# A change to a kernel

A Trainium2 kernel in raw Bass for eight cores. Each change is traced through the code before it is run; then its result is given, and at the end why.

## The inputs

From the reference program:

~~~python
kernel_name = 'mk_prb_d1_jaxref_r8_709e4a'
_drawn_inputs = setup_inputs
def setup_inputs(seed: int=0):
    np.random.seed(seed)
    _w = jnp.asarray
    def _L0_attn_setup():
        import jax, jax.numpy as jnp
        import numpy as np
        B, S, D = (4, 256, 256)
        H, HD = (16, 128)
        key = jax.random.key(seed)
        ks = jax.random.split(key, 5)
        sd = 1.0 / np.sqrt(D)
        return {'hidden_states': jax.random.normal(ks[0], (B, S, D), dtype=jnp.float32), 'Wq': jax.random.uniform(ks[1], (D, H * HD), jnp.float32, -sd, sd), 'Wk': jax.random.uniform(ks[2], (D, H * HD), jnp.float32, -sd, sd), 'Wv': jax.random.uniform(ks[3], (D, H * HD), jnp.float32, -sd, sd), 'Wo': jax.random.uniform(ks[4], (H * HD, D), jnp.float32, -sd, sd)}
    _L0_attn_in = _L0_attn_setup()
    def _L0_ffn_setup():
        import jax, jax.numpy as jnp
        import numpy as np
        HID = 256
        INTER = 1024
        NEXP = 8
        TOPK = 2
        EPS = 1e-05
        def _mock_fused_moe(x, selected_experts, routing_weights, expert_weight):
            y = jnp.einsum('bsh,hd->bsd', x, expert_weight)
            scale = routing_weights.sum(axis=-1, keepdims=True)
            return y * scale
        key = jax.random.key(seed)
        ks = jax.random.split(key, 6)
        s = lambda fan_in: 1.0 / np.sqrt(fan_in)
        return {'hidden_states': jax.random.normal(ks[0], (4, 512, HID), dtype=jnp.float32), 'gate_w': jax.random.uniform(ks[1], (HID, NEXP), jnp.float32, -s(HID), s(HID)), 'up_w': jax.random.uniform(ks[2], (HID, INTER), jnp.float32, -s(HID), s(HID)), 'down_w': jax.random.uniform(ks[3], (INTER, HID), jnp.float32, -s(INTER), s(INTER)), 'expert_weight': jax.random.normal(ks[4], (HID, HID), dtype=jnp.float32), 'ln_gamma': jnp.ones((HID,), jnp.float32), 'ln_beta': jnp.zeros((HID,), jnp.float32)}
    _L0_ffn_in = _L0_ffn_setup()
    _d = {'L0_attn_hidden_states': _L0_attn_in['hidden_states'], 'L0_attn_Wq': _L0_attn_in['Wq'], 'L0_attn_Wk': _L0_attn_in['Wk'], 'L0_attn_Wv': _L0_attn_in['Wv'], 'L0_attn_Wo': _L0_attn_in['Wo'], 'L0_ffn_gate_w': _L0_ffn_in['gate_w'], 'L0_ffn_up_w': _L0_ffn_in['up_w'], 'L0_ffn_down_w': _L0_ffn_in['down_w'], 'L0_ffn_expert_weight': _L0_ffn_in['expert_weight'], 'L0_ffn_ln_gamma': _L0_ffn_in['ln_gamma'], 'L0_ffn_ln_beta': _L0_ffn_in['ln_beta']}
    _x0 = _d['L0_attn_hidden_states']
    _d['L0_attn_hidden_states'] = jax.random.normal(jax.random.fold_in(jax.random.key(seed), 1), (4, 1024, 256), dtype=_x0.dtype)
    del _x0
    return _d
def setup_inputs(seed=0):
    import zlib
    import numpy as np
    out = dict(_drawn_inputs(seed))
    spreads = {'L0_ffn_ln_gamma': (1.0, 0.2), 'L0_ffn_ln_beta': (0.0, 0.1)}
    factors = {}
    for name, (base, spread) in spreads.items():
        noise = np.random.default_rng([zlib.crc32(name.encode()), seed]).standard_normal(out[name].shape)
        drawn = base * np.exp(spread * noise) if base else spread * noise
        out[name] = jnp.asarray(drawn.astype(out[name].dtype))
    for name, factor in factors.items():
        out[name] = (out[name] * factor).astype(out[name].dtype)
    return out
~~~

## The kernel

This version passes the check below. Parts that the changes do not touch are left out, as marked.

~~~python
from contextlib import ExitStack
import numpy as np
import concourse.bass as bass
import concourse.mybir as mybir
F32 = mybir.dt.float32
F32R = mybir.dt.float32r
I32 = mybir.dt.int32
ALU = mybir.AluOpType
ACT = mybir.ActivationFunctionType
CORES = 8
B, S, D = 4, 1024, 256
HEADS, P = 16, 128
INTER, EXPERTS = 1024, 8
BLOCK = 64
OWN = S // 2
KT = D // P
NT = S // P
QT = OWN // P
IT = INTER // P
GW = D + EXPERTS
PAIRS = HEADS // 2
SCALE = float(P) ** -0.5
EPS = 1e-5
MASKED = 1e30
RSQRT_GUESS = float(0x5F3759DF)
BANK = 512
SC = [0, 2]
OUT_BANK = 6
LAST_BANK = 0
TAIL = NT - 2
GROUP = 32
GROUPS = P // GROUP
WARM_UP = 44
WARM_AGAIN = 20
POOL_LO = tuple(range(TAIL))
SLOTS = QT * (QT + 1) // 2
FFN_BY = 2
PART_QK, PART_V, PART_O = (0, 1), 2, 3
EG, UP, DOWN = 4, 5, 6
PROLOGUE = [
# ... lines 41 to 59 left out
    ("flip", 2, 3, None),
]
PERIOD = [
    ("pv", -1, 5, None), ("pv", -1, 6, None), ("out", -1, 0, None), ("v", 1, 0, 1), ("part", 0, 0, None),
    ("scores", 2, 0, None), ("part", 0, 1, None), ("part", 0, 2, None), ("exp", 2, 0, None), ("scores", 2, 1, None),
    ("v", 1, 1, 3), ("flip", 2, 0, None), ("weights", 4, 0, None), ("weights", 2, 2, None), ("qk", 3, 0, 4), ("exp", 2, 1, None), ("wo", -1, 0, 7),
    ("pv", 0, 0, None), ("part", 0, 3, None), ("scores", 2, 2, None), ("qk", 3, 1, 5), ("pv", 0, 1, None), ("flip", 2, 1, None),
    ("part", 0, 4, None), ("part", 0, 5, None), ("exp", 2, 2, None), ("scores", 2, 3, None), ("fin", 0, 0, None),
    ("pv", 0, 2, None), ("flip", 2, 2, None), ("qk", 3, 2, 4), ("pv", 0, 3, None), ("exp", 2, 3, None), ("flip", 2, 3, None),
    ("pv", 0, 4, None), ("wo", -1, 1, 7), ("weights", 0, 3, None), ("add", 0, 0, None),
]
EPILOGUE = [
    ("part", -3, 0, None), ("scores", -1, 0, None), ("v", -1, 1, 3), ("scores", -1, 1, None), ("pv", -3, 0, None),
    ("exp", -1, 0, None), ("part", -3, 1, None), ("part", -3, 2, None), ("scores", -1, 2, None), ("part", -3, 3, None),
    ("wo", -4, 0, 5), ("pv", -3, 1, None), ("scores", -1, 3, None), ("pv", -3, 2, None), ("exp", -1, 1, None),
    ("exp", -1, 2, None), ("pv", -3, 3, None), ("part", -3, 4, None), ("part", -3, 5, None),
    ("v", -1, 2, 4), ("exp", -1, 3, None), ("pv", -3, 4, None), ("wo", -4, 1, 0), ("pv", -3, 5, None), ("pv", -3, 6, None),
    ("out", -3, 0, None), ("part", -2, 0, None), ("part", -2, 1, None), ("v", -1, 3, 4), ("part", -2, 2, None),
    ("turn", -1, 0, 7), ("wo", -3, 0, 3), ("part", -2, 3, None), ("pv", -2, 0, None), ("part", -2, 4, None), ("pv", -2, 1, None),
    ("part", -2, 5, None), ("pv", -2, 2, None), ("wo", -3, 1, 2), ("weights", -1, 3, None), ("part", -1, 0, 7), ("pv", -2, 3, None), ("pv", -2, 4, None),
    ("pv", -2, 5, None), ("pv", -2, 6, None), ("turn", -1, 1, 5), ("out", -2, 0, None), ("turn", -1, 2, 1), ("part", -1, 1, 5),
    ("turn", -1, 3, 4), ("turn", -1, 4, 3), ("pv", -1, 0, None), ("part", -1, 2, 1), ("wo", -2, 0, 2), ("part", -1, 3, 4),
    ("wo", -2, 1, 7), ("pv", -1, 1, None), ("pv", -1, 2, None), ("part", -1, 4, 3), ("turn", -1, 5, 2), ("turn", -1, 6, 1),
    ("pv", -1, 3, None), ("pv", -1, 4, None), ("part", -1, 5, 2), ("pv", -1, 5, None), ("part", -1, 6, 1), ("pv", -1, 6, None),
    ("out", -1, 0, None), ("out", -1, 1, None), ("wo", -1, 0, 2), ("wo", -1, 1, 5),
]
def all_steps():
    steps = []
    epilogue = [(kind, n + (PAIRS if kind in ("v", "weights") else HEADS), i, bank) for kind, n, i, bank in EPILOGUE]
    placed = {step[:3] for step in PROLOGUE + epilogue}
    for period in range(-6, HEADS + 3):
        for kind, ahead, i, bank in PERIOD:
            n = period + ahead
            if not 0 <= n < HEADS or (kind, n) == ("flip", HEADS - 1):
                continue
            if kind == "v":
                steps.append((kind, n // 2, 2 * (n % 2) + i, bank))
            elif kind == "fin":
                if n < QT // 2:
                    steps.append((kind, n, i, bank))
            elif kind == "add":
                if FFN_BY <= n < FFN_BY + QT:
                    steps.append((kind, n, n - FFN_BY, bank))
            elif kind == "weights":
                part = n % 2 if i == 0 else i
                if (i == 0 and n > 1) or (i == PART_V and n % 2 == 0 and n > 1) or (i == PART_O and n % 2 == 0):
                    steps.append((kind, n // 2, part, bank))
            else:
                steps.append((kind, n, i, bank))
    return PROLOGUE + [step for step in steps if step[:3] not in placed] + epilogue
STEPS = all_steps()
def layer_kernel(nc, x, x_own, w, up_w, down_w, eg_w, causal, gamma, beta, out):
    with ExitStack() as ctx:
        def sb(name, shape, dt=F32):
            return ctx.enter_context(nc.sbuf_tensor(name, shape, dt))
        def sem(name):
            return ctx.enter_context(nc.semaphore(name))
        xT_hi, xT_lo = (sb(f"xT_{h}", [P, KT, S], F32R) for h in ("hi", "lo"))
        xq_eg = sb("xq_eg_or_moved0", [P, 2 * KT * (OWN + GW)], F32R)
        xq_hi, xq_lo = (xq_eg[:, a:a + KT * OWN].rearrange("p (k n) -> p k n", k=KT) for a in (0, KT * OWN))
        eg_hi, eg_lo = (xq_eg[:, a:a + KT * GW].rearrange("p (k n) -> p k n", k=KT) for a in (2 * KT * OWN, 2 * KT * OWN + KT * GW))
        qk_hi, qk_lo = (sb(f"qk_{h}", [P, 2, OWN + S], F32R) for h in ("hi", "lo"))
        v0, v1 = sb("v0", [P, 2, NT * 2 * P], F32R), sb("v1_or_hidden", [P, 2, NT * 2 * P], F32R)
        v_hi, v_lo = ([v[:, h, :].rearrange("p (t c) -> p t c", t=NT) for v in (v0, v1)] for h in (0, 1))
# ... lines 124 to 127 left out
        oT_hi, oT_lo = up_pt[:, 6 * OWN:7 * OWN], up_pt[:, 7 * OWN:8 * OWN]
        v_tail = sb("v_tail_or_eg_raw", [P, 2, 2 * 2 * P])
        SEEN = (2 + 4 + 6 + 8) * P
# ... lines 131 to 133 left out
        w_hi, w_lo = (sb(f"w_{h}", [P, 4, 512], F32R) for h in ("hi", "lo"))
# ... lines 135 to 143 left out
        acc, y = xin[:, 0:QT, :], xin[:, QT:NT, :]
# ... lines 145 to 153 left out
        ps = ctx.enter_context(nc.psum_tensor("ps", [P, 8 * BANK], F32))
        def bank(b, lo=0, n=BANK):
            return ps[:, b * BANK + lo:b * BANK + lo + n]
        s_x = sem("x_loaded")
        s_eg, s_upraw, s_downraw = sem("eg_loaded"), sem("up_loaded"), sem("down_loaded")
        s_mask, s_gb, s_acc_x, s_out = sem("mask_loaded"), sem("gamma_beta_loaded"), sem("x_own_loaded"), sem("out_stored")
# ... lines 160 to 179 left out
        s_othi, s_otlo = sem("oT_hi_made"), sem("oT_lo_made")
        s_wo, s_acc = sem("wo_done"), sem("acc_added")
        def sc_cols(i):
            return ps[:, SC[i % 2] * BANK:SC[i % 2] * BANK + 2 * P * (i + 1)]
        def prob_at(i):
            lo = P * i * (i + 1)
            return prob[:, lo:lo + 2 * P * (i + 1)]
        def slot_of(g, t):
            return (0, 3, 5, 6)[g] + t
        def blocks_of(n, gs, t):
            tiles = blocks[n % 2][:, :].rearrange("p (b t j) -> p t b j", t=SLOTS, j=GROUP)
            return tiles[:, slice(slot_of(gs[0], t), slot_of(gs[-1], t) + 1, max(1, slot_of(gs[-1], t) - slot_of(gs[0], t))), :, :]
        def moved_of(n, kt):
            g = kt // 2
            first = slot_of(g, g)
            tile = moved[n % 2].rearrange("p (r a t j) -> p r a t j", r=2, t=SLOTS, j=GROUP)[:, kt % 2, :, first:first + QT - g, :]
            return tile.rearrange("p a t j -> p t a j")
        def move(n, m):
            a, b = divmod(m, GROUPS)
            source = blocks[n % 2][GROUP * a:GROUP * (a + 1), :].rearrange("p (r b w) -> p r b w", r=2, b=GROUPS)
            target = moved[n % 2][GROUP * b:GROUP * (b + 1), :].rearrange("p (r a w) -> p r a w", r=2, a=GROUPS)
            return target[:, :, a, :], source[:, :, b, :]
        def qk_out(h, u, parts):
            at = (u + 1) % 3 * OWN
            return parts[:, h % 2, at:at + OWN]
        def up_cols(t, i):
            return t[:, :, i * 2 * P:(i + 1) * 2 * P]
        def v_out(p, u, parts):
            return parts[p % 2][:, 2 * u:2 * u + 2, :].rearrange("p t c -> p (t c)")
        def parts(kt, lo):
            return [t[:, kt % 3, lo:OWN] for t in (pT_hi, pT_lo)]
        def by_slot(part):
            return part.rearrange("p (t a j) -> p t a j", a=GROUPS, j=GROUP)
        def lo_by_pool(n, kt):
            return kt in POOL_LO and n < HEADS - 2
        def lo_count(n, kt):
            return sum(lo_by_pool(h, k) == lo_by_pool(n, kt) for h in range(n + 1) for k in range(TAIL) if (h, k) <= (n, kt))
        def made_by(kind, n, i):
            where = next(step[3] for step in STEPS if step[:3] == (kind, n, i))
            before = STEPS[:[step[:3] for step in STEPS].index((kind, n, i)) + 1]
            return where, sum(step[0] == kind and step[1] == n and step[3] == where for step in before)
        def wait_moved(engine, n):
            engine.wait_ge(s_moved[n % 2], 16 * GROUPS * GROUPS * (n // 2 + 1))
        def out_piece(n, i):
            if n < HEADS - 1:
                return OUT_BANK, slice(0, OWN), TAIL
            return ((OUT_BANK, slice(0, OWN // 2), TAIL // 2), (LAST_BANK, slice(OWN // 2, OWN), TAIL))[i]
        def pv_count(n, kt):
            return (TAIL + 1) * n + kt + 1
        def deviations(engine, link, ts):
            r, t, u = rstd[:, ts], tmp[:, ts], tmp2[:, ts]
            def times_sum(dst, a, c, b):
                if engine is nc.vector:
                    return engine.scalar_tensor_tensor(out=dst, in0=a, scalar=c, in1=b, op0=ALU.add, op1=ALU.mult)
                link(engine.tensor_scalar(u, a, c, None, ALU.add))
                return engine.tensor_tensor(dst, u, b, ALU.mult)
            engine.tensor_scalar(halved[:, ts], moments[:, ts, 1], EPS, -0.5, ALU.add, ALU.mult)
            link(engine.tensor_scalar(shifted[:, ts], moments[:, ts, 1], EPS, None, ALU.add))
            link(engine.tensor_scalar(r.bitcast(I32), shifted[:, ts].bitcast(I32), -0.5, RSQRT_GUESS, ALU.mult, ALU.add))
            link(engine.tensor_tensor(t, r, halved[:, ts], ALU.mult))
            link(engine.tensor_tensor(t, t, r, ALU.mult))
            engine.tensor_scalar(halved[:, ts], halved[:, ts], 1.5 ** 3, None, ALU.mult)
            link(times_sum(shifted[:, ts], t, 5.0 / 3.0, t))
            link(times_sum(r, shifted[:, ts], 1.25, r))
            link(engine.tensor_tensor(t, r, halved[:, ts], ALU.mult))
            link(engine.tensor_tensor(t, t, r, ALU.mult))
            return times_sum(r, t, 1.5 ** 2, r)
        block = ctx.enter_context(nc.Block())
        @block.sync
        def _(sp):
            sp.dma_start(xin[:, :, :], x).then_inc(s_x, 16)
            sp.dma_start(w_raw[:, PART_V, :], w[0, PART_V]).then_inc(s_first[PART_V], 16)
            sp.dma_start(w_raw[:, 0, :], w[0, 0]).then_inc(s_first[0], 16)
            sp.dma_start(prob[:, 0:KT * INTER], up_w).then_inc(s_upraw, 16)
            sp.dma_start(eg_raw, eg_w).then_inc(s_eg, 16)
            sp.dma_start(w_raw[:, 1, :], w[0, 1]).then_inc(s_first[1], 16)
            sp.dma_start(down_raw, down_w).then_inc(s_downraw, 16)
            sp.dma_start(mask[:, S - 2 * P:S], causal).then_inc(s_mask, 16)
            sp.dma_start(w_raw[:, PART_O, :], w[0, PART_O]).then_inc(s_first[PART_O], 16)
            sp.dma_start(gb[:, 0, :], gamma.rearrange("(a d) -> a d", a=1).broadcast_to([P, D])).then_inc(s_gb, 16)
            sp.dma_start(gb[:, 1, :], beta.rearrange("(a d) -> a d", a=1).broadcast_to([P, D])).then_inc(s_gb, 16)
            for dst, src in ((xq_hi, xT_hi), (xq_lo, xT_lo)):
                sp.wait_ge(s_xtlo, QT)
                for k in range(KT):
                    own = src[:, k, :].rearrange("p (u o j) -> p u o j", o=2, j=BLOCK)[:, :, 0, :]
                    sp.dma_start(dst[:, k, :].rearrange("p (u j) -> p u j", j=BLOCK).bitcast(F32), own.bitcast(F32)).then_inc(s_xq, 16)
            sp.wait_ge(s_xt, QT)
            sp.dma_start(acc, x_own).then_inc(s_acc_x, 16)
            for n in range(HEADS - 1):
                sp.wait_ge(s_flip, 4 * n + 4)
                if n == 0:
                    sp.wait_ge(s_ex, QT)
                elif n == 1:
                    sp.wait_ge(s_dn, QT)
                else:
                    sp.wait_ge(s_pv, pv_count(n - 2, TAIL))
                for m in range(GROUPS * GROUPS):
                    sp.dma_start(*move(n, m)).then_inc(s_moved[n % 2], 16)
            for i in range(2):
                sp.wait_ge(s_acc, 2 * (HEADS - 1) + i + 1)
                sp.dma_start(out[:, 2 * i:2 * i + 2, :], acc[:, 2 * i:2 * i + 2, :]).then_inc(s_out, 16)
            sp.wait_ge(s_out, 2 * 16)
        @block.gpsimd
        def _(pool):
            links = [0]
            def link(ins, _=None):
                links[0] += 1
                ins.then_inc(s_pool, 1)
                pool.wait_ge(s_pool, links[0])
            def split_low(p, part):
                pool.wait_ge(s_whi[part], p + 1)
                low(w_lo[:, part, :], w_raw[:, part, :], w_hi[:, part, :]).then_inc(s_wlo[part], 1)
                next_raw(p, part)
            def next_raw(p, part):
                if p + 1 < PAIRS:
                    pool.wait_ge(s_wlo[part], p + 1)
                    pool.dma_start(w_raw[:, part, :], w[p + 1, part]).then_inc(s_raw[part], 16)
            def low(dst, raw, high):
                return pool.tensor_tensor(dst, raw, high.bitcast(F32), ALU.subtract)
            link(pool.memset(ident[:, :], 0.0))
            pool.affine_select(out=ident[:, :], in_=ident[:, :], compare_op=ALU.not_equal, fill=1.0, base=0,
                               pattern=[[-1, P]], channel_multiplier=1).then_inc(s_const, 1)
            link(pool.memset(mask[:, 0:S - 2 * P], 0.0))
            eg_flat = [t[:, :, :].rearrange("p k n -> p (k n)") for t in (eg_hi, eg_lo)]
            down_flat = [t[:, :, :].rearrange("p i n -> p (i n)") for t in (down_hi, down_lo)]
            for kind, n, i, where in STEPS:
                if kind == "split":
                    if n in (*PART_QK, PART_V, PART_O):
                        if where == "pool":
                            split_low(0, n)
                        else:
                            next_raw(0, n)
                    elif where != "pool":
                        continue
                    elif n == EG:
                        pool.wait_ge(s_eghi, 1)
                        low(eg_flat[1], eg_raw, eg_flat[0]).then_inc(s_eglo, 1)
                    elif n == UP:
                        pool.wait_ge(s_uphi, i + 1)
                        low(up_cols(up_lo, i), up_cols(up_raw, i), up_cols(up_hi, i)).then_inc(s_uplo_pool, 1)
                    elif n == DOWN:
                        pool.wait_ge(s_dnhi, 1)
                        low(down_flat[1], down_raw, down_flat[0]).then_inc(s_dnlo, 1)
                elif kind == "hid":
                    j, cols = 4 * n + i, slice(i * 512, (i + 1) * 512)
                    pool.wait_ge(s_hhi, j + 1)
                    low(hid_lo[:, cols], relu[:, 2 + j % 2, :], hid_hi[:, cols]).then_inc(s_hlo, 1)
                elif kind == "weights":
                    split_low(n, i)
                elif kind == "part" and lo_by_pool(n, i):
                    pool.wait_ge(s_pthi, TAIL * n + i + 1)
                    lo = P * (i // 2)
                    h, l = parts(i, lo)
                    low(by_slot(l), moved_of(n, i), by_slot(h)).then_inc(s_ptlo_pool, 1)
                elif kind == "fin" and n == QT // 2 - 1:
                    pool.wait_ge(s_moments, 2)
                    deviations(pool, link, slice(0, QT)).then_inc(s_rstd, 1)
                elif kind == "beta":
                    pool.wait_ge(s_gb, 32)
                    pool.wait_ge(s_acc_x, 16)
                    for t in range(QT):
                        pool.tensor_tensor(acc[:, t, :], acc[:, t, :], gb[:, 1, :], ALU.add).then_inc(s_beta, 1)
        @block.tensor
        def _(pe):
            free = {}
            def take(*banks):
                for b in banks:
                    if b in free:
                        pe.wait_ge(*free[b])
            def three(dst, w_parts, m_parts, first, final):
                for i, (a, c) in enumerate(((0, 1), (1, 0), (0, 0))):
                    mm = pe.matmul(dst, w_parts[a], m_parts[c], start=first and i == 0, stop=final and i == 2)
                return mm
            def own_x(k, lo=0, n=OWN):
                return [t[:, k, 2 * lo:2 * (lo + n)].rearrange("p (u o j) -> p u o j", o=2, j=BLOCK)[:, :, 0, :] for t in (xT_hi, xT_lo)]
            pe.wait_ge(s_const, 1)
# ... lines 356 to 360 left out
            for kind, n, i, where in STEPS:
                if kind == "xturn":
                    take(where)
                    for a in range(2):
                        by, count = made_by("scale", 0, 2 * i + a)
                        pe.wait_ge(s_xn if by == "dve" else s_xn_act, count)
                        for k in range(KT):
                            mm = pe.transpose(bank(where, (k * 2 + a) * P, P), xin[:, 2 * i + a, k * P:(k + 1) * P], ident[:, :])
                    mm.then_inc(s_xt, 1)
                    free[where] = (s_xtlo, i + 1)
                elif kind == "qk":
                    take(where)
                    pe.wait_ge(s_wlo[n % 2], n // 2 + 1)
                    if n == 0:
                        pe.wait_ge(s_xtlo, QT if i else QT // 2)
                    for k in range(KT):
                        at = ((i < 2) * KT + k) * P
                        m = own_x(k) if i == 2 else (xT_hi[:, k, i * BANK:(i + 1) * BANK], xT_lo[:, k, i * BANK:(i + 1) * BANK])
                        mm = three(bank(where), (w_hi[:, n % 2, at:at + P], w_lo[:, n % 2, at:at + P]), m, k == 0, k == KT - 1)
                    mm.then_inc(s_qk, 1)
                    free[where] = (s_qklo, 3 * n + i + 1)
                elif kind == "v":
# ... lines 383 to 386 left out
                    for a in range(2):
                        t = 2 * i + a
                        for k in range(KT):
                            cols = slice(k * 2 * P, (k + 1) * 2 * P)
                            mm = three(bank(where, a * 2 * P, 2 * P), (xT_hi[:, k, t * P:(t + 1) * P], xT_lo[:, k, t * P:(t + 1) * P]),
                                       (w_hi[:, PART_V, cols], w_lo[:, PART_V, cols]), k == 0, k == KT - 1)
                    mm.then_inc(s_v, 1)
                    free[where] = (s_vlo, 3 * n + i + 1) if i < 3 else (s_vtail, n + 1)
                elif kind == "expert":
# ... lines 396 to 398 left out
                    for k in range(KT):
                        mm = three(bank(where, 0, GW), (xq_hi[:, k, i * P:(i + 1) * P], xq_lo[:, k, i * P:(i + 1) * P]),
                                   (eg_hi[:, k, :], eg_lo[:, k, :]), k == 0, k == KT - 1)
                    mm.then_inc(s_ex, 1)
                    free[where] = (s_exread, i + 1)
                elif kind == "up":
                    take(where)
                    by, count = made_by("split", UP, i)
                    pe.wait_ge(s_uplo if by == "dve" else s_uplo_pool, count)
                    pe.wait_ge(s_xtlo, 2 * n + 2)
                    for a in range(2):
                        cols = slice((2 * i + a) * P, (2 * i + a + 1) * P)
                        for k in range(KT):
                            mm = three(bank(where, a * 2 * P, 2 * P), (up_hi[:, k, cols], up_lo[:, k, cols]), own_x(k, n * 2 * P, 2 * P),
                                       k == 0, k == KT - 1)
                    mm.then_inc(s_up, 1)
                    free[where] = (s_sq, 4 * n + i + 1)
                elif kind == "down":
# ... lines 417 to 419 left out
                    for it in range(IT):
                        at = it * 2 * P + (i % 2) * P
                        mm = three(bank(where, 0, D), (hid_hi[:, at:at + P], hid_lo[:, at:at + P]), (down_hi[:, it, :], down_lo[:, it, :]),
                                   it == 0, it == IT - 1)
                    mm.then_inc(s_dn, 1)
                    free[where] = (s_y, i + 1)
                elif kind == "scores":
                    pe.wait_ge(s_qklo, 3 * n + 3)
                    here = (SC[i % 2], SC[i % 2] + 1) if i >= 2 else (SC[i % 2],)
                    take(*here)
                    q = slice(i * P, (i + 1) * P)
                    width = 2 * P * (i + 1)
                    for lo in range(0, width, BANK):
                        hi = min(width, lo + BANK)
                        ks = slice(OWN + lo, OWN + hi)
                        mm = three(sc_cols(i)[:, lo:hi], (qk_hi[:, n % 2, q], qk_lo[:, n % 2, q]), (qk_hi[:, n % 2, ks], qk_lo[:, n % 2, ks]), True, True)
                    mm.then_inc(s_sc, 1)
                    for b in here:
                        free[b] = (s_exp, 4 * n + i + 1)
                elif kind == "turn":
                    take(where)
                    pe.wait_ge(s_exp, 4 * n + QT)
                    if i < TAIL:
                        for t in range(i // 2, QT):
                            mm = pe.transpose(bank(where, t * P, P), prob_at(t)[:, i * P:(i + 1) * P], ident[:, :])
                        free[where] = (s_ptlo, lo_count(n, i))
                    else:
                        for a in range(2):
                            mm = pe.transpose(bank(where, a * P, P), prob_at(QT - 1)[:, (i + a) * P:(i + a + 1) * P], ident[:, :])
                        free[where] = (s_tail, 1)
                    mm.then_inc(s_turned, 1)
                elif kind == "pv":
                    h = slice((n % 2) * P, (n % 2 + 1) * P)
                    last = n == HEADS - 1
                    if i == 0:
                        pe.wait_ge(s_vlo, 3 * (n // 2) + 3)
                        take(OUT_BANK, *([LAST_BANK] if last else []))
                    pieces = [(OUT_BANK, 0, OWN // 2), (LAST_BANK, OWN // 2, OWN)] if last else [(OUT_BANK, 0, OWN)]
                    if i < TAIL:
                        pe.wait_ge(s_ptlo_pool if lo_by_pool(n, i) else s_ptlo, lo_count(n, i))
                        for b, lo, hi in pieces:
                            lo = max(lo, BLOCK * i)
                            if lo < hi:
                                final = last and hi < OWN and BLOCK * (i + 1) == hi
                                m = [t[:, i % 3, lo:hi] for t in (pT_hi, pT_lo)]
                                mm = three(bank(b, lo, hi - lo), (v_hi[n // 2 % 2][:, i, h], v_lo[n // 2 % 2][:, i, h]), m, i == 0, final)
                    else:
                        pe.wait_ge(s_vtail, n // 2 + 1)
                        if last:
                            pe.wait_ge(s_tail, 1)
                        else:
                            wait_moved(pe, n)
                        for a in range(2):
                            v = v_tail[:, n // 2 % 2, a * 2 * P:(a + 1) * 2 * P]
                            queries = (2 - a) * BLOCK
                            seen = last_tail[:, (a + 1) * P - queries:(a + 1) * P] if last else moved_of(n, i + a)[:, 0, GROUPS - queries // GROUP:, :]
                            mm = pe.matmul(bank(pieces[-1][0], OWN - queries, queries), v[:, h], seen, start=False, stop=a == 1)
                    mm.then_inc(s_pv, 1)
                    free[OUT_BANK] = (s_otlo, n + 1)
                    if last:
                        free[LAST_BANK] = (s_otlo, n + 2)
                elif kind == "wo":
                    take(where)
                    if i == 0 or n == HEADS - 1:
                        pe.wait_ge(s_otlo, n + 1 + i)
                    pe.wait_ge(s_wlo[PART_O], n // 2 + 1)
                    for a in range(2):
                        t = 2 * i + a
                        cols = slice((n % 2) * D, (n % 2 + 1) * D)
                        mm = three(bank(where, a * D, D), (oT_hi[:, t * P:(t + 1) * P], oT_lo[:, t * P:(t + 1) * P]),
                                   (w_hi[:, PART_O, cols], w_lo[:, PART_O, cols]), True, True)
                    mm.then_inc(s_wo, 1)
                    free[where] = (s_acc, 2 * n + i + 1)
        @block.scalar
        def _(act):
            def hi(dst, src, scale=1.0):
                return act.activation(dst, src, ACT.Copy, scale=scale)
            for kind, n, i, where in STEPS:
                if kind == "split":
                    if n == EG:
                        act.wait_ge(s_eg, 16)
                        hi(eg_hi[:, :, :].rearrange("p k n -> p (k n)"), eg_raw).then_inc(s_eghi, 1)
                    elif n == UP:
                        act.wait_ge(s_upraw, 16)
                        hi(up_cols(up_hi, i), up_cols(up_raw, i)).then_inc(s_uphi, 1)
                    elif n == DOWN:
                        act.wait_ge(s_downraw, 16)
                        hi(down_hi[:, :, :], down_raw.rearrange("p (i n) -> p i n", i=IT)).then_inc(s_dnhi, 1)
                    else:
                        act.wait_ge(s_first[n], 16)
                        hi(w_hi[:, n, :], w_raw[:, n, :]).then_inc(s_whi[n], 1)
                elif kind == "weights":
                    if n == 0:
                        act.wait_ge(s_first[i], 16)
                    else:
                        act.wait_ge(s_raw[i], 16 * n)
                        if i in PART_QK:
                            act.wait_ge(s_qk, 3 * (2 * (n - 1) + i) + 3)
                        elif i == PART_V:
                            act.wait_ge(s_v, 4 * n)
                        else:
                            act.wait_ge(s_wo, 4 * n)
                    hi(w_hi[:, i, :], w_raw[:, i, :]).then_inc(s_whi[i], 1)
                elif kind == "xturn":
                    act.wait_ge(s_xt, i + 1)
                    hi(xT_hi[:, :, i * 2 * P:(i + 1) * 2 * P], bank(where).rearrange("p (k n) -> p k n", k=KT)).then_inc(s_xthi, 1)
                elif kind == "scale" and where == "act":
                    act.wait_ge(s_offset, 1)
                    act.activation(xin[:, i, :], xin[:, i, :], ACT.Identity, bias=offset[:, i:i + 1], scale=rstd[:, i:i + 1]).then_inc(s_xn_act, 1)
                elif kind == "qk":
                    act.wait_ge(s_qk, 3 * n + i + 1)
                    hi(qk_out(n, i, qk_hi), bank(where), -SCALE if i == 2 else 1.0).then_inc(s_qkhi, 1)
                elif kind == "v":
                    act.wait_ge(s_v, 4 * n + i + 1)
                    if n == 1:
                        act.wait_ge(s_dn, QT)
                    if i < 3:
                        hi(v_out(n, i, v_hi), bank(where)).then_inc(s_vhi, 1)
                    else:
                        if n == 0:
                            act.wait_ge(s_eglo, 1)
                        hi(v_tail[:, n % 2, :], bank(where)).then_inc(s_vtail, 1)
                elif kind == "up":
                    j = 4 * n + i
# ... lines 544 to 547 left out
                elif kind == "hid":
                    j = 4 * n + i
                    act.wait_ge(s_sq, j + 1)
                    if n == 1:
                        act.wait_ge(s_dn, 2)
                    hi(hid_hi[:, i * 512:(i + 1) * 512], relu[:, 2 + j % 2, :]).then_inc(s_hhi, 1)
                elif kind == "exp":
                    act.wait_ge(s_max, 4 * n + i + 1)
# ... lines 556 to 565 left out
                elif kind == "part":
# ... lines 567 to 572 left out
                    if i == TAIL:
                        wait_moved(act, n - 2)
                        hi(last_tail, bank(where, 0, 2 * P)).then_inc(s_tail, 1)
                        continue
                    if TAIL * n + i >= 3:
                        act.wait_ge(s_pv, pv_count(*divmod(TAIL * n + i - 3, TAIL)))
                    lo = P * (i // 2)
                    if n == HEADS - 1:
                        hi(parts(i, lo)[0], bank(where, lo, OWN - lo)).then_inc(s_pthi, 1)
                    else:
                        hi(by_slot(parts(i, lo)[0]), moved_of(n, i)).then_inc(s_pthi, 1)
                elif kind == "out":
                    b, cols, done = out_piece(n, i)
                    act.wait_ge(s_pv, pv_count(n, done))
                    hi(oT_hi[:, cols], bank(b)[:, cols]).then_inc(s_othi, 1)
        @block.vector
        def _(dve):
            links = [0]
            def link(ins):
                links[0] += 1
                ins.then_inc(s_dve, 1)
                dve.wait_ge(s_dve, links[0])
            def statistics(src, t):
                links[0] += 1
                dve.bn_stats(stats[:, t, :], src).then_inc(s_dve, 1)
            def take_moments(first, last):
                dve.wait_ge(s_dve, links[0])
                for t in range(first, last):
                    ins = dve.bn_aggr(moments[:, t, :], stats[:, t, :])
                ins.then_inc(s_moments, 1)
            for kind, n, i, where in STEPS:
                if kind == "norm":
# ... lines 605 to 608 left out
                    dve.wait_ge(s_moments, 1)
                    deviations(dve, link, slice(0, NT)).then_inc(s_rstd, 1)
                    dve.wait_ge(s_rstd, 1)
                    dve.scalar_tensor_tensor(out=offset[:, :], in0=moments[:, :, 0], scalar=-1.0, in1=rstd[:, :], op0=ALU.mult, op1=ALU.mult).then_inc(s_offset, 1)
                elif kind == "scale" and where == "dve":
                    dve.tensor_scalar(xin[:, i, :], xin[:, i, :], moments[:, i, 0:1], rstd[:, i:i + 1], ALU.subtract, ALU.mult).then_inc(s_xn, 1)
                elif kind == "split" and where == "dve":
                    if n == UP:
                        dve.wait_ge(s_uphi, i + 1)
                        dve.tensor_tensor(up_cols(up_lo, i), up_cols(up_raw, i), up_cols(up_hi, i).bitcast(F32), ALU.subtract).then_inc(s_uplo, 1)
                    elif n == EG:
                        dve.wait_ge(s_eghi, 1)
                        dve.tensor_tensor(eg_lo[:, :, :].rearrange("p k n -> p (k n)"), eg_raw, eg_hi[:, :, :].rearrange("p k n -> p (k n)").bitcast(F32),
                                          ALU.subtract).then_inc(s_eglo, 1)
                    else:
                        dve.wait_ge(s_whi[n], 1)
                        dve.tensor_tensor(w_lo[:, n, :], w_raw[:, n, :], w_hi[:, n, :].bitcast(F32), ALU.subtract).then_inc(s_wlo[n], 1)
                elif kind == "xturn":
                    cols = slice(i * 2 * P, (i + 1) * 2 * P)
                    dve.wait_ge(s_xthi, i + 1)
                    dve.tensor_tensor(xT_lo[:, :, cols], bank(where).rearrange("p (k n) -> p k n", k=KT), xT_hi[:, :, cols].bitcast(F32),
                                      ALU.subtract).then_inc(s_xtlo, 1)
                elif kind == "qk":
                    dve.wait_ge(s_qkhi, 3 * n + i + 1)
# ... lines 633 to 638 left out
                elif kind == "v":
                    if i < 3:
                        dve.wait_ge(s_vhi, 3 * n + i + 1)
                        dve.tensor_tensor(v_out(n, i, v_lo), bank(where), v_out(n, i, v_hi).bitcast(F32), ALU.subtract).then_inc(s_vlo, 1)
                elif kind == "expert":
                    dve.wait_ge(s_ex, i + 1)
# ... lines 645 to 665 left out
                elif kind == "add":
                    dve.wait_ge(s_rstd, 2)
                    dve.scalar_tensor_tensor(out=y[:, i, :], in0=y[:, i, :], scalar=moments[:, i, 0:1], in1=gb[:, 0, :],
                                             op0=ALU.subtract, op1=ALU.mult).then_inc(s_yn, 1)
                    dve.wait_ge(s_yn, i + 1)
                    dve.wait_ge(s_acc, 2 * n)
                    dve.scalar_tensor_tensor(out=acc[:, i, :], in0=y[:, i, :], scalar=rstd[:, i:i + 1], in1=acc[:, i, :],
                                             op0=ALU.mult, op1=ALU.add).then_inc(s_fin, 1)
                elif kind == "scores":
                    dve.wait_ge(s_sc, 4 * n + i + 1)
                    if n == 0 and i == 0:
                        dve.wait_ge(s_mask, 16)
                        dve.wait_ge(s_pool, 2)
                    at = 4 * (n % 4) + i
                    dve.tensor_tensor_reduce(out=sc_cols(i), in0=sc_cols(i), in1=mask[:, S - 2 * P * (i + 1):S], scale=1.0, scalar=MASKED,
                                             op0=ALU.add, op1=ALU.min, accum_out=neg_max[:, at:at + 1]).then_inc(s_max, 1)
                elif kind == "flip":
                    dve.wait_ge(s_exp, 4 * n + i + 1)
                    if n == 0:
                        dve.wait_ge(s_dnlo, 1)
                    elif n == 1:
                        dve.wait_ge(s_hlo, 8)
                    else:
                        dve.wait_ge(s_moved[n % 2], 16 * GROUPS * GROUPS * (n // 2))
                    for gs in [tuple(range(g, min(g + 2, i + 1))) for g in range(0, i + 1, 2)]:
                        keys = prob_at(i)[:, 2 * P * gs[0]:2 * P * (gs[-1] + 1)].rearrange("p (g b j) -> p g b j", g=len(gs), j=GROUP)
                        ins = dve.transpose(blocks_of(n, gs, i), keys)
                    ins.then_inc(s_flip, 1)
                elif kind == "part" and i < TAIL and not lo_by_pool(n, i):
                    lo = P * (i // 2)
                    h, l = parts(i, lo)
                    dve.wait_ge(s_pthi, TAIL * n + i + 1)
                    if n == HEADS - 1:
                        dve.tensor_tensor(l, bank(where, lo, OWN - lo), h.bitcast(F32), ALU.subtract).then_inc(s_ptlo, 1)
                        continue
                    dve.tensor_tensor(by_slot(l), moved_of(n, i), by_slot(h).bitcast(F32), ALU.subtract).then_inc(s_ptlo, 1)
                elif kind == "out":
                    four = slice(4 * (n % 4), 4 * (n % 4) + 4)
                    b, cols, _ = out_piece(n, i)
                    dve.wait_ge(s_othi, n + 1 + i)
                    dve.tensor_tensor(oT_lo[:, cols], bank(b)[:, cols], oT_hi[:, cols].bitcast(F32), ALU.subtract).then_inc(s_otlo, 1)
                    if i == 0:
                        dve.reciprocal(prob_rcp[:, four], prob_sum[:, four]).then_inc(s_rcp, 1)
                elif kind == "wo":
                    dve.wait_ge(s_rcp, n + 1)
                    if n == 0:
                        dve.wait_ge(s_beta, QT)
                    else:
                        dve.wait_ge(s_acc, 2 * (n - 1) + i + 1)
                    if FFN_BY <= n < FFN_BY + QT and (n - FFN_BY) // 2 == i:
                        dve.wait_ge(s_fin, n - FFN_BY + 1)
                    dve.wait_ge(s_wo, 2 * n + i + 1)
                    for a in range(2):
                        t = 2 * i + a
                        at = 4 * (n % 4) + t
                        ins = dve.scalar_tensor_tensor(out=acc[:, t, :], in0=bank(where, a * D, D), scalar=prob_rcp[:, at:at + 1],
                                                       in1=acc[:, t, :], op0=ALU.mult, op1=ALU.add)
                    ins.then_inc(s_acc, 1)
def causal_mask(parity):
    mask = np.zeros((2, BLOCK, 2, 2, BLOCK), np.float32)
    mask[0, :, 1] = MASKED
    for a in range(2):
        mask[a, :, a, 0, :][np.triu_indices(BLOCK, 1)] = MASKED
        if parity == 0:
            mask[a, :, a, 1, :] = MASKED
    return mask.reshape(P, 2 * P)
def build_program(nc, shapes):
    args = [nc.dram_tensor(name, shape, F32, kind="ExternalInput").ap() for name, shape in shapes]
    out = nc.dram_tensor("out", (P, QT, D), F32, kind="ExternalOutput").ap()
    layer_kernel(nc, *args, out)
def kernel(L0_attn_hidden_states, L0_attn_Wq, L0_attn_Wk, L0_attn_Wv, L0_attn_Wo, L0_ffn_gate_w, L0_ffn_up_w, L0_ffn_down_w,
           L0_ffn_expert_weight, L0_ffn_ln_gamma, L0_ffn_ln_beta):
    import concourse.bacc as bacc
    from concourse.bass_utils import run_bass_kernel_spmd
    def rows(a):
        return np.asarray(a).reshape(-1, P, a.shape[1]).transpose(1, 0, 2)
    def by_head(a):
        return rows(a).reshape(P, KT, HEADS, P).transpose(2, 0, 1, 3)
    q, k = (by_head(a).reshape(PAIRS, 2, P, KT * P) for a in (L0_attn_Wq, L0_attn_Wk))
    v = rows(L0_attn_Wv).reshape(P, KT, PAIRS, 2 * P).transpose(2, 0, 1, 3).reshape(PAIRS, 1, P, 512)
# ... lines 746 to 751 left out
    }
    x = np.asarray(L0_attn_hidden_states).reshape(B, NT, 2, BLOCK, D)
    in_maps = []
    for core in range(CORES):
# ... lines 756 to 766 left out
    for core in range(CORES):
# ... lines 768 to 771 left out
~~~

## The check

Each version is built for the chip and then run in the instruction-level simulator with its race detector on. The run must end, and the outputs must be finite and agree with the reference within bounds. A version can fail by a data race, a semaphore race, a deadlock, NaN or inf, wrong values, a read of memory that it has not written, or a refusal by the build. The simulator fills memory that was never written with NaN and refuses most reads of bytes that still belong to an earlier tile.

## Change 1, to the kernel above

~~~diff
--- before.py
+++ after.py
@@ -81,7 +81,7 @@
     ("turn", -1, 3, 4), ("turn", -1, 4, 3), ("pv", -1, 0, None), ("part", -1, 2, 1), ("wo", -2, 0, 2), ("part", -1, 3, 4),
     ("wo", -2, 1, 7), ("pv", -1, 1, None), ("pv", -1, 2, None), ("part", -1, 4, 3), ("turn", -1, 5, 2), ("turn", -1, 6, 1),
     ("pv", -1, 3, None), ("pv", -1, 4, None), ("part", -1, 5, 2), ("pv", -1, 5, None), ("part", -1, 6, 1), ("pv", -1, 6, None),
-    ("out", -1, 0, None), ("out", -1, 1, None), ("wo", -1, 0, 2), ("wo", -1, 1, 5),
+    ("out", -1, 0, None), ("out", -1, 1, None), ("out", -1, 2, None), ("wo", -1, 0, 2), ("wo", -1, 1, 5), ("wo", -1, 2, 7),
 ]
 def all_steps():
     steps = []
@@ -223,7 +223,9 @@
         def out_piece(n, i):
             if n < HEADS - 1:
                 return OUT_BANK, slice(0, OWN), TAIL
-            return ((OUT_BANK, slice(0, OWN // 2), TAIL // 2), (LAST_BANK, slice(OWN // 2, OWN), TAIL))[i]
+            return ((OUT_BANK, slice(0, 2 * P), 2 * P // BLOCK - 1), (LAST_BANK, slice(2 * P, 3 * P), TAIL - 1), (LAST_BANK, slice(3 * P, OWN), TAIL))[i]
+        def wo_tiles(n, i):
+            return ((0, 1), (2,), (3,))[i] if n == HEADS - 1 else (2 * i, 2 * i + 1)
         def pv_count(n, kt):
             return (TAIL + 1) * n + kt + 1
         def deviations(engine, link, ts):
@@ -275,10 +277,11 @@
                     sp.wait_ge(s_pv, pv_count(n - 2, TAIL))
                 for m in range(GROUPS * GROUPS):
                     sp.dma_start(*move(n, m)).then_inc(s_moved[n % 2], 16)
-            for i in range(2):
+            for i in range(3):
                 sp.wait_ge(s_acc, 2 * (HEADS - 1) + i + 1)
-                sp.dma_start(out[:, 2 * i:2 * i + 2, :], acc[:, 2 * i:2 * i + 2, :]).then_inc(s_out, 16)
-            sp.wait_ge(s_out, 2 * 16)
+                ts = wo_tiles(HEADS - 1, i)
+                sp.dma_start(out[:, ts[0]:ts[-1] + 1, :], acc[:, ts[0]:ts[-1] + 1, :]).then_inc(s_out, 16)
+            sp.wait_ge(s_out, 3 * 16)
         @block.gpsimd
         def _(pool):
             links = [0]
@@ -460,7 +463,7 @@
                         for b, lo, hi in pieces:
                             lo = max(lo, BLOCK * i)
                             if lo < hi:
-                                final = last and hi < OWN and BLOCK * (i + 1) == hi
+                                final = last and i == (2 * P // BLOCK - 1 if hi < OWN else TAIL - 1)
                                 m = [t[:, i % 3, lo:hi] for t in (pT_hi, pT_lo)]
                                 mm = three(bank(b, lo, hi - lo), (v_hi[n // 2 % 2][:, i, h], v_lo[n // 2 % 2][:, i, h]), m, i == 0, final)
                     else:
@@ -473,7 +476,7 @@
                             v = v_tail[:, n // 2 % 2, a * 2 * P:(a + 1) * 2 * P]
                             queries = (2 - a) * BLOCK
                             seen = last_tail[:, (a + 1) * P - queries:(a + 1) * P] if last else moved_of(n, i + a)[:, 0, GROUPS - queries // GROUP:, :]
-                            mm = pe.matmul(bank(pieces[-1][0], OWN - queries, queries), v[:, h], seen, start=False, stop=a == 1)
+                            mm = pe.matmul(bank(pieces[-1][0], OWN - queries, queries), v[:, h], seen, start=False, stop=a == 1, skip_group_check=last)
                     mm.then_inc(s_pv, 1)
                     free[OUT_BANK] = (s_otlo, n + 1)
                     if last:
@@ -483,8 +486,7 @@
                     if i == 0 or n == HEADS - 1:
                         pe.wait_ge(s_otlo, n + 1 + i)
                     pe.wait_ge(s_wlo[PART_O], n // 2 + 1)
-                    for a in range(2):
-                        t = 2 * i + a
+                    for a, t in enumerate(wo_tiles(n, i)):
                         cols = slice((n % 2) * D, (n % 2 + 1) * D)
                         mm = three(bank(where, a * D, D), (oT_hi[:, t * P:(t + 1) * P], oT_lo[:, t * P:(t + 1) * P]),
                                    (w_hi[:, PART_O, cols], w_lo[:, PART_O, cols]), True, True)
@@ -711,12 +713,11 @@
                     if n == 0:
                         dve.wait_ge(s_beta, QT)
                     else:
-                        dve.wait_ge(s_acc, 2 * (n - 1) + i + 1)
+                        dve.wait_ge(s_acc, 2 * (n - 1) + min(i, 1) + 1)
                     if FFN_BY <= n < FFN_BY + QT and (n - FFN_BY) // 2 == i:
                         dve.wait_ge(s_fin, n - FFN_BY + 1)
                     dve.wait_ge(s_wo, 2 * n + i + 1)
-                    for a in range(2):
-                        t = 2 * i + a
+                    for a, t in enumerate(wo_tiles(n, i)):
                         at = 4 * (n % 4) + t
                         ins = dve.scalar_tensor_tensor(out=acc[:, t, :], in0=bank(where, a * D, D), scalar=prob_rcp[:, at:at + 1],
                                                        in1=acc[:, t, :], op0=ALU.mult, op1=ALU.add)
~~~

### Trace

1. The hunks in order.
 - EPILOGUE: adds `("out", -1, 2, None)` and `("wo", -1, 2, 7)` for head 15.
 - `out_piece`: head 15 now has three pieces, columns 0:256 in bank 6, and 256:384 and 384:512 both in bank 0. New `wo_tiles`.
 - sync: three stores on `s_acc` and `s_out`.
 - PE `pv`: `final` is redefined for banks 6 and 0.
 - PE `pv` tail: `skip_group_check=last`.
 - PE `wo`: tiles come from `wo_tiles`; head 15 uses banks 2, 5, 7.
 - DVE `wo`: `min(i, 1)` in the `s_acc` wait, tiles from `wo_tiles`.

2. Schedule. `all_steps` maps -1 to head 15 for `out` and `wo`, giving ("out", 15, 2) and ("wo", 15, 2, 7). The epilogue is appended whole, and the PERIOD versions of placed steps are filtered. PERIOD has only `out` 0 and `wo` 0 and 1, so nothing is duplicated. The final order is pv(15,5), part(15,6), pv(15,6), out 0, out 1, out 2, wo 0, wo 1, wo 2.

3. Are the new pieces complete when they are read? In `pv`, key tile i writes from `lo = max(lo, BLOCK * i)`. Tile 3 starts at 192 and tile 4 at 256, so columns 0:256 need tiles 0 to 3; the wait index is 2*128/64-1 = 3. Tile 5 writes 320:512. The tail takes `queries = (2 - a) * BLOCK`, so a=0 writes 384:512 and a=1 writes 448:512. Columns 256:384 are thus complete after tile 5, and `TAIL - 1` = 5. Columns 384:512 need the tail, index 6. With `pv_count(15, kt)` = 7*15+kt+1, the waits are 109, 111 and 112. The values read are the right ones.

4. Accumulation flags. `final` for bank 6 (hi=256) holds at i==3, as before. For bank 0 (hi=512) it now holds at i==5, where previously it never held. The tail then adds with `start=False`. The Trainium skill (PSUM page) says that `last_mm` has no observable effect and that a matmul without `first_mm` adds where the bit is set; i=0 set the bits of 256:512 with `start` true. So the tail still adds and the sums stay right. `skip_group_check=last` is passed to a builder whose code is not printed; nothing visible contradicts the name.

5. `s_othi` and `s_otlo` counts. Heads 0 to 14 give 15 increments each. Head 15 gives 16, 17, 18. DVE waits `n + 1 + i` = 16, 17, 18, and PE `wo` waits `s_otlo` at 16, 17, 18. All are reached. `free[LAST_BANK]` = (s_otlo, 17) is set at pv(15,·), but no later step takes bank 0, so that count, now short of the third piece, is never used.

6. PE `wo` banks. wo(15,2) takes bank 7. Its last user is wo(14,1,7), so `free[7]` = (s_acc, 2*14+1+1 = 30). DVE makes 30 at wo(14,1), before the head 15 `wo` steps. Banks 2 and 5 are taken as before. With `wo_tiles(15, 1)` = (2,), a=0 writes columns 0:256 of bank 5, and DVE reads `bank(where, a * D, D)` with the same a and t. For n < 15 the tuple is (2i, 2i+1), unchanged. This matches on both engines.

7. `s_acc` and the stores. DVE for head 15 waits 2*14 + min(i,1) + 1 = 29, 30, 30, which cover the earlier writes of acc tiles 0,1 and 2,3. The increments reach 31, 32, 33, and sync waits 31, 32, 33. The stores are tiles 0:2, 2:3, 3:4. Each store reads only tiles whose update precedes its count, DVE being a FIFO queue. `s_out` reaches 48, which is `3 * 16`. There is no deadlock here. `reciprocal` runs only at i == 0, so `s_rcp` is 16 as required.

8. oT write against wo(14). ACT out(15,0) writes `oT_hi[:, 0:256]` after s_pv 109, whose matmul follows wo(14,1) on PE. The Trainium skill (TensorE page) says matmuls start and complete in program order, so the reads of oT by wo(14) are over. Pieces 1 and 2 wait longer still. wo(15,0) reads only tiles 0 and 1, disjoint from columns 256:512 that are still being written.

9. Bank 0 around piece 1. ACT executes `act.wait_ge(s_pv, pv_count(n, done))` with 111, then reads `bank(b)[:, cols]`, which is bank 0 columns 256:384. PE after pv(15,5) goes to pv(15,6): it waits `s_vtail` 8 and `s_tail` 1, then writes `bank(pieces[-1][0], OWN - queries, queries)`, bank 0 columns 384:512 and 448:512. Does anything order the two? `s_tail` is raised by ACT in part(15,6), which is before out 0 in ACT's queue. From there PE is free to write while ACT runs out 0 and then out 1. ACT out 1 asks for 111, the count of pv(15,5), not 112. PE waits on nothing from out 1 before pv(15,6). The ACT read of bank 0 and the PE write of bank 0 are therefore unordered. The bytes are disjoint, but both cover all 128 partitions of one bank.

10. The PSUM page states that two engines on the same bank and quadrant collide even at disjoint columns, a PE write against a ScalarE read included. In the old code piece 1 waited index 6, so the tail had finished, and piece 0 read bank 6 while PE wrote bank 0. That separation is gone for piece 1.

11. DVE on bank 0. DVE out 1 waits `s_othi` 17, then reads bank 0 columns 256:384 to make `oT_lo`. It has no wait on s_pv 112 of its own, so it too is unordered with the tail matmuls. Meanwhile ACT goes straight from out 1 to out 2, which waits s_pv 112 and reads bank 0 columns 384:512. ACT out 2 does not wait for `s_otlo` 17. Once 112 has come, ACT out 2 and DVE out 1 both become ready when out 1 completes and read the same bank together; the page counts two reads as a collision too. With pv(15,6) likely done by the end of out 0, this pair overlaps on the ordinary schedule, while the pair of step 9 depends on timing.

12. Weighing. Indices, semaphore counts, stores and sums all close, so wrong values, hang and semaphore race have little support. What stays open is bank 0: the ACT read of 256:384 (wait 111) and the DVE read of piece 1, each against the PE tail write of 384:512, and the DVE read of piece 1 against the ACT read of piece 2. No semaphore orders any of these pairs. A pass remains possible if only overlapping bytes are compared, since the columns are disjoint. The forecast is a PSUM bank conflict on bank 0 in the last head.

Verdict before the run: it fails with a data race (chance of passing: 30 in 100).

### Result

The version failed with a data race.

~~~text
PsumBankConflict: PSUM bank conflict (core 0): Activation READ(ps) and the earlier PE WRITE(ps) both use PSUM bank 0, partitions 0-31, and nothing orders them: the earlier instruction is PE instruction #1788 and engine Activation is only synchronized with PE instructions through #1786.
Prior Instruction I-3119 :  PE Matmult out=[dt.float32@ps_set+448:[[4096, 128], [1, 64]]] in=[dt.float32@blocks1_or_relu_set+192:[[2560, 128], [1, 64]], dt.float32@v_tail_or_eg_raw_set+896:[[1024, 128], [1, 128]]] start_tensor_calc=False stop_tensor_calc=True tile_size=(128, 128) tile_position=(0, 0)  update:S[pv_done]++1
Current Instruction I-3903 : ACT Activation wait:S[pv_done]>=111 out=[dt.float32r@up_or_pT_set+3328:[[4096, 128], [1, 128]]] in=[dt.float32@ps_set+256:[[4096, 128], [1, 128]], 0, 1, 0] func=ActivationFunctionType.Copy  update:S[oT_hi_made]++1
~~~

## Trying a fix

Step 9 found it: I-3903 reads ps columns 256:384 after `pv_done` 111, unordered with I-3119, the tail matmul on 448:512, in bank 0. Separate banks for pieces 1 and 2 also part step 11's readers and keep piece 1 before the tail; bank 5 can serve.

~~~diff
--- before.py
+++ after.py
@@ -28,4 +28,5 @@
 OUT_BANK = 6
 LAST_BANK = 0
+TAIL_BANK = 5
 TAIL = NT - 2
 GROUP = 32
@@ -82,5 +83,5 @@
     ("wo", -2, 1, 7), ("pv", -1, 1, None), ("pv", -1, 2, None), ("part", -1, 4, 3), ("turn", -1, 5, 2), ("turn", -1, 6, 1),
     ("pv", -1, 3, None), ("pv", -1, 4, None), ("part", -1, 5, 2), ("pv", -1, 5, None), ("part", -1, 6, 1), ("pv", -1, 6, None),
-    ("out", -1, 0, None), ("out", -1, 1, None), ("out", -1, 2, None), ("wo", -1, 0, 2), ("wo", -1, 1, 5), ("wo", -1, 2, 7),
+    ("out", -1, 0, None), ("out", -1, 1, None), ("out", -1, 2, None), ("wo", -1, 0, 2), ("wo", -1, 1, 4), ("wo", -1, 2, 7),
 ]
 def all_steps():
@@ -224,5 +225,5 @@
             if n < HEADS - 1:
                 return OUT_BANK, slice(0, OWN), TAIL
-            return ((OUT_BANK, slice(0, 2 * P), 2 * P // BLOCK - 1), (LAST_BANK, slice(2 * P, 3 * P), TAIL - 1), (LAST_BANK, slice(3 * P, OWN), TAIL))[i]
+            return ((OUT_BANK, slice(0, 2 * P), 2 * P // BLOCK - 1), (LAST_BANK, slice(2 * P, 3 * P), TAIL - 1), (TAIL_BANK, slice(3 * P, OWN), TAIL))[i]
         def wo_tiles(n, i):
             return ((0, 1), (2,), (3,))[i] if n == HEADS - 1 else (2 * i, 2 * i + 1)
@@ -457,6 +458,6 @@
                     if i == 0:
                         pe.wait_ge(s_vlo, 3 * (n // 2) + 3)
-                        take(OUT_BANK, *([LAST_BANK] if last else []))
-                    pieces = [(OUT_BANK, 0, OWN // 2), (LAST_BANK, OWN // 2, OWN)] if last else [(OUT_BANK, 0, OWN)]
+                        take(OUT_BANK, *([LAST_BANK, TAIL_BANK] if last else []))
+                    pieces = [(OUT_BANK, 0, 2 * P), (LAST_BANK, 2 * P, 3 * P), (TAIL_BANK, 3 * P, OWN)] if last else [(OUT_BANK, 0, OWN)]
                     if i < TAIL:
                         pe.wait_ge(s_ptlo_pool if lo_by_pool(n, i) else s_ptlo, lo_count(n, i))
@@ -464,5 +465,5 @@
                             lo = max(lo, BLOCK * i)
                             if lo < hi:
-                                final = last and i == (2 * P // BLOCK - 1 if hi < OWN else TAIL - 1)
+                                final = last and hi < OWN and BLOCK * (i + 1) == hi
                                 m = [t[:, i % 3, lo:hi] for t in (pT_hi, pT_lo)]
                                 mm = three(bank(b, lo, hi - lo), (v_hi[n // 2 % 2][:, i, h], v_lo[n // 2 % 2][:, i, h]), m, i == 0, final)
@@ -477,9 +478,10 @@
                             queries = (2 - a) * BLOCK
                             seen = last_tail[:, (a + 1) * P - queries:(a + 1) * P] if last else moved_of(n, i + a)[:, 0, GROUPS - queries // GROUP:, :]
-                            mm = pe.matmul(bank(pieces[-1][0], OWN - queries, queries), v[:, h], seen, start=False, stop=a == 1, skip_group_check=last)
+                            mm = pe.matmul(bank(pieces[-1][0], OWN - queries, queries), v[:, h], seen, start=False, stop=a == 1)
                     mm.then_inc(s_pv, 1)
                     free[OUT_BANK] = (s_otlo, n + 1)
                     if last:
                         free[LAST_BANK] = (s_otlo, n + 2)
+                        free[TAIL_BANK] = (s_otlo, n + 3)
                 elif kind == "wo":
                     take(where)
~~~

Pieces 0, 1 and 2 now lie in banks 6, 0 and 5, so the tail matmuls and each reader meet no other piece. Bank 5 is taken after part(15,1) frees it; wo(15,1) moves to bank 4, freed by part(15,3). Accumulation groups stop at tiles 3 and 5 and at the tail, so the group check can stand. The remaining risk is a hidden bank use or a fault in the three stores; both look small. Chance of passing: 88 in 100.

The patched version passed the check.

The run confirms that three banks remove the reported conflict; the patched version was not run on a chip. It cures the fault: piece 1 still waits for tile 5 only. It costs six more `three` calls, 18 matmuls, in head 15, and pv(15,0) now also waits for part(15,1) to leave bank 5. No run tested alone dropping `skip_group_check=last`, the `final` line or moving wo(15,1) to bank 4.

## Why change 1 failed

The message names one bank, partitions 0-31 and two accesses that nothing orders. The PSUM page of the Trainium skill gives the rule: two engines that access one bank and quadrant at the same time collide at any columns, two reads included. Before the change `(LAST_BANK, slice(OWN // 2, OWN), TAIL)` kept ACT off bank 0 until the tail was done, and no later ACT output piece followed to meet DVE's read there. On a chip an overlap would raise the collision error and mostly give wrong data in the reader; not run.

The trace in hindsight. The forecast was right, and steps 9 and 10 decided it. The recounted waits 109, 111 and 112, the `s_acc` totals 31 to 33 and the `s_otlo` counts 16 to 18 hold, and the patched version keeps them. Step 11's second pair, DVE piece 1 against ACT piece 2, is a real gap in the printed code, since ACT does not wait for `s_otlo` 17; the failing run stopped before it. The patched version lacks it, because the two pieces lie in banks 0 and 5. The result settles step 12's doubt: disjoint columns do not excuse a shared bank. Step 4 left `skip_group_check` unjudged; the patched version passes without it, with the group of columns 384:512 open until the tail.

To carry over. When a change starts evacuating part of a PSUM bank earlier, check that every write or read by another engine in that bank and the same quadrants is ordered with it, not only accesses to the columns read.
